# A change to a kernel

A Trainium2 kernel in Tile for eight cores. Each change is traced through the code before it is run; then its result is given, and at the end why.

## The inputs

From the reference program:

~~~python
kernel_name = 'mk_flamingo_gated_d1_seqx_r8_1c1614'
~~~

The reference program's inputs, by name, type and shape, before any split over the cores:

~~~text
x: bfloat16 [64, 128, 128]
ctx_512: bfloat16 [64, 77, 64]
g_xattn: bfloat16 [1]
g_ffn: bfloat16 [1]
L0_xattn_Wq: bfloat16 [128, 128]
L0_xattn_bq: bfloat16 [128]
L0_xattn_Wk: bfloat16 [64, 128]
L0_xattn_bk: bfloat16 [128]
L0_xattn_Wv: bfloat16 [64, 128]
L0_xattn_bv: bfloat16 [128]
L0_xattn_Wo: bfloat16 [128, 128]
L0_xattn_bo: bfloat16 [128]
L0_ffn_Wg: bfloat16 [128, 8]
L0_ffn_bg: bfloat16 [8]
L0_ffn_W1: bfloat16 [8, 128, 512]
L0_ffn_b1: bfloat16 [8, 512]
L0_ffn_W2: bfloat16 [8, 512, 128]
L0_ffn_b2: bfloat16 [8, 128]
~~~

## The kernel

This version passes the check below. Parts that the changes do not touch are left out, as marked.

~~~python
import numpy as np
import ml_dtypes
from concourse import mybir
AF = mybir.ActivationFunctionType
AL = mybir.AluOpType
BF = mybir.dt.bfloat16
F32 = mybir.dt.float32
LAT = {"T": 230, "V": 140, "S": 200, "G": 170, "D": 0}
HB = (0, 1, 3, 4, 5)
NT = 5
KV = 77
def input_shard_spec():
    ax = ("core_a", "core_b", "hbm")
    return {"x": (ax, None, None), "ctx_512": (ax, None, None)}
def _consts():
    c = np.zeros((128, 196), np.float32)
    c[:, :128] = np.eye(128)
    on = np.zeros((128, 20, 3), np.float32)
    for u in range(20):
        t = u % 5
        for r in range(128):
            row = 128 * t + r
            if row < 8 * KV:
                on[r, u, row // KV - HB[t]] = 1.0
    c[:, 128:188] = on.reshape(128, 60)
    for p in range(128):
        c[p, 188 + (p // 8) % 8] = 1.0
    return c.astype(ml_dtypes.bfloat16)
def _head_rows():
    c = np.zeros((16, 2, 640), np.float32)
    for hf in range(2):
        for r in range(8 * KV):
            c[8 * hf + r // KV, hf, r] = -1.0
    return c.astype(ml_dtypes.bfloat16)
class Lazy:
    def __init__(self, pool, shape, dtype, name, tag=None, bufs=None):
        self.args = (pool, shape, dtype, name, tag, bufs)
        self.tag = tag or name
        self.bufs = bufs
        self.t = None
    def __getitem__(self, k):
        if self.t is None:
            pool, shape, dtype, name, tag, bufs = self.args
# ... lines 44 to 61 stand in the diff
            deps = set()
            for k in o["r"]:
                if k in lastw:
                    deps.add(lastw[k])
                readers.setdefault(k, []).append(o["i"])
            for k in o["w"]:
                if k in lastw:
                    deps.add(lastw[k])
                for q in readers.get(k, ()):
                    if q != o["i"]:
                        deps.add(q)
                lastw[k] = o["i"]
                readers[k] = []
            deps.discard(o["i"])
            o["deps"] = deps
            o["lz"] = []
            for k in o["r"] + o["w"]:
                z = k[0] if isinstance(k, tuple) else k
                if isinstance(z, Lazy):
                    users.setdefault(z, []).append(o["i"])
                    if z not in o["lz"]:
                        o["lz"].append(z)
        self.users = users
        tail = [0.0] * len(self.ops)
        for o in reversed(self.ops):
            t = tail[o["i"]] + o["engs"][0][1] + LAT[o["engs"][0][0]]
            tail[o["i"]] = t
# ... lines 89 to 96 stand in the diff
        order = []
        given = {}
        def slot_time(z):
            ring = self.ring.setdefault(z.tag, [])
            if z in given or len(ring) < z.bufs:
                return 0.0
            old = ring[-z.bufs]
            t = 0.0
            for u in self.users.get(old, ()):
                if u not in fin:
# ... lines 107 to 117 stand in the diff
                    s = slot_time(z)
                    if s is None:
                        ok = False
                        break
                    t0 = max(t0, s)
                if not ok:
                    continue
                for k in o["r"] + o["w"]:
                    t0 = max(t0, avail.get(k, 0.0))
                pick = None
                for e, c in o["engs"]:
                    st = max(t0, self.free[e])
                    for d in o["deps"]:
                        l = LAT[eng_of[d]]
                        if eng_of[d] == e:
                            l = 0 if e == "T" else (130 if e == "V" else 60)
                        st = max(st, fin[d] + l)
                    if pick is None or st + c < pick[0] + pick[2]:
                        pick = (st, e, c)
                best.setdefault(pick[1], []).append((pick[0], -o["key"], i, pick[2]))
            assert best, "no op can be placed"
            e = min(best, key=lambda q: min(best[q])[0])
            s0 = min(best[e])[0]
            st, _, i, c = min((b for b in best[e] if b[0] <= s0 + slack), key=lambda b: (b[1], b[0]))
            fin[i] = st + c
            eng_of[i] = e
            self.free[e] = st + c
            for z in ops[i]["lz"]:
                if z not in given:
                    given[z] = True
# ... lines 148 to 162 stand in the diff
    nc = tc.nc
    V, S, G, T = nc.vector, nc.scalar, nc.gpsimd, nc.tensor
    ET = mybir.EngineType
    AX = mybir.AxisListType
    out = outs[0]
    x, ctx = ins["x"], ins["ctx_512"]
    from contextlib import ExitStack
    with ExitStack() as es:
        cp = es.enter_context(tc.sbuf_pool(name="cp", bufs=1))
        wp = es.enter_context(tc.sbuf_pool(name="wp", bufs=2))
        big = es.enter_context(tc.psum_pool(name="big", bufs=2))
        yps = es.enter_context(tc.psum_pool(name="yps", bufs=2))
        mps = es.enter_context(tc.psum_pool(name="mps", bufs=2))
        cst = cp.tile([128, 196], BF, name="cst")
        ctab = nc.inline_tensor(_consts(), name="ctab")
        htab = nc.inline_tensor(_head_rows(), name="htab")
        hneg = cp.tile([16, 2, 640], BF, name="hneg")
        xs = [cp.tile([128, 2, 128], BF, name=f"xs{g}") for g in range(4)]
        xv = x[:, :, :].rearrange("(g b) t d -> g (b t) d", g=4)
        cx = cp.tile([KV, 8, 64], BF, name="cx")
        wq = cp.tile([128, 128], BF, name="wq")
        wk = cp.tile([64, 128], BF, name="wk")
        wv = cp.tile([64, 128], BF, name="wv")
        wo = cp.tile([128, 128], BF, name="wo")
        bqk = cp.tile([128, 2], BF, name="bqk")
        bvc = cp.tile([128, 1], BF, name="bvc")
        gts = cp.tile([128, 2], BF, name="gts")
        bor = cp.tile([1, 128], BF, name="bor")
        wg = cp.tile([128, 8], BF, name="wg")
        wgb = cp.tile([128, 8], BF, name="wgb")
        wgp = cp.tile([128, 8], BF, name="wgp")
        b2s = cp.tile([8, 128], BF, name="b2s")
# ... lines 195 to 198 left out
        mK = cp.tile([128, 8, KV], BF, name="mK")
        ident = cst[:, 0:128]
        oV = cst[:, 128:188].rearrange("p (u j) -> p u j", u=20)
        xn = [cp.tile([128, 2, 128], BF, name=f"xn{g}") for g in range(4)]
        x2n = [cp.tile([128, 2, 128], BF, name=f"x2n{g}") for g in range(4)]
        kbd = [cp.tile([128, 2, 640], BF, name=f"kbd{g}") for g in range(4)]
        vbd = [cp.tile([128, 20, 3, 9], BF, name=f"vbd{g}") for g in range(4)]
        nhalf = cp.tile([128, 4], F32, name="nhalf")
        ones = cp.tile([128, 1], F32, name="ones")
        onr = cp.tile([1, 128], BF, name="onr")
        flg = cp.tile([128, 4], F32, name="flg")
        bad = cp.tile([1, 1], mybir.dt.int32, name="bad")
        W1 = ins["L0_ffn_W1"][:, :, :].rearrange("e d f -> d e f")
        W2 = ins["L0_ffn_W2"][:, :, :].rearrange("e (p c) d -> p e c d", c=4)
        def xload(g, eng):
            eng.dma_start(out=xs[g][:], in_=xv[g].rearrange("(p j) d -> p j d", j=2))
        def col(dst, n, eng):
            eng.dma_start(out=dst, in_=ins[n][:].unsqueeze(1))
        A = nc.sync
        xload(0, A)
        A.dma_start(out=cst[:], in_=ctab[:, :])
        A.dma_start(out=cx[:], in_=ctx[:, :, :].rearrange("b k c -> k b c"))
        A.dma_start(out=wk[:], in_=ins["L0_xattn_Wk"][:, :])
        A.dma_start(out=wq[:], in_=ins["L0_xattn_Wq"][:, :])
        col(bqk[:, 1:2], "L0_xattn_bk", A)
        col(bqk[:, 0:1], "L0_xattn_bq", A)
        A.dma_start(out=wv[:], in_=ins["L0_xattn_Wv"][:, :])
        xload(1, A)
        A.dma_start(out=gts[:, 0:1], in_=ins["g_xattn"][:].partition_broadcast(128))
        A.dma_start(out=gts[:, 1:2], in_=ins["g_ffn"][:].partition_broadcast(128))
        A.dma_start(out=wo[:], in_=ins["L0_xattn_Wo"][:, :])
        col(bvc[:], "L0_xattn_bv", A)
        A.dma_start(out=bor[:], in_=ins["L0_xattn_bo"][:].unsqueeze(0))
        xload(2, A)
        xload(3, A)
        A.dma_start(out=w1p[127:128, :, :], in_=ins["L0_ffn_b1"][:, :].unsqueeze(0))
        for e0 in (0, 4):
            es_ = slice(e0, e0 + 4)
            A.dma_start(out=w1[:, es_, :], in_=W1[:, es_, :])
            A.dma_start(out=w1b[:, es_, :], in_=ins["L0_ffn_W1"][es_, 127, :].partition_broadcast(128))
            A.dma_start(out=w2[:, es_, :, :], in_=W2[:, es_, :, :])
            if e0 == 0:
                A.dma_start(out=wgp[127:128, :], in_=ins["L0_ffn_bg"][:].unsqueeze(0))
                A.dma_start(out=wg[:], in_=ins["L0_ffn_Wg"][:, :])
# ... lines 243 to 258 stand in the diff
        bog = cp.tile([1, 128], BF, name="bog")
        ctR = cp.tile([64, 8, 3, KV], BF, name="ctR")
        qT = [cp.tile([128, 2, 2, 64], BF, name=f"qT{g}") for g in range(4)]
        x2 = [cp.tile([128, 2, 128], F32, name=f"x2{g}") for g in range(4)]
        x2T = [cp.tile([128, 2, 128], BF, name=f"x2T{g}") for g in range(4)]
        wgt = [cp.tile([128, 2, 8], F32, name=f"wgt{g}") for g in range(4)]
        acc0 = [cp.tile([128, 2, 128], F32, name=f"acc{g}") for g in range(4)]
        every = [cp.tile([128, 8, 256], BF, name=f"every{g}") for g in range(4)]
        o = [cp.tile([128, 2, 128], BF, name=f"o{g}") for g in range(4)]
# ... lines 268 to 280 stand in the diff
            op([("V", 20)], lambda e: e.memset(ones[:], 1.0), w=["ones"], pr=9e4)
            op([("V", 140)], lambda e: e.memset(onr[:], 1.0), w=["onr"], pr=9e4)
            for g in range(4):
                op([("G", 40)], lambda e, g=g: e.memset(x2n[g][:, :, 127:128], 1.0), w=[("x2n1", g)], pr=9e4)
                op([("G", 70)], lambda e, g=g: e.memset(kbd[g][:, :, 616:640], 0.0), w=[("kbdz", g)], pr=9e4)
# ... lines 286 to 300 stand in the diff
                op([("S", 564)], lambda e: e.copy(
                    ctR[:, b, 1:3, :], pt[:, :, 0:KV].unsqueeze(2).to_broadcast([64, 4, 2, KV])),
                    r=[pt], w=[("c1", q)], pr=pr)
            else:
                for rr in (1, 2):
                    op([("G", 420)], lambda e, rr=rr: e.tensor_copy(ctR[:, b, rr, :], ctR[:, b, 0, :]),
                       r=[("c0", q)], w=[("c1", q)], pr=pr)
        def layernorm(src, ks, dst, kd, ncol, eng, pr):
            st = W([128, 2, 6], F32, "st")
            mv = W([128, 2, 2], F32, "mv")
            ve = W([128, 2], F32, "ve")
            rs = W([128, 2], F32, "rs")
            for j in range(2):
                op([("V", 202)], lambda e, j=j: e.bn_stats(st[:, j, :], src[:, j, :]), r=ks(j), w=[(st, j)], pr=pr)
            for j in range(2):
                op([("V", 75)], lambda e, j=j: e.bn_aggr(mv[:, j, :], st[:, j, :]), r=[(st, j)], w=[(mv, j)], pr=pr)
            op([("V", 70)], lambda e: e.tensor_scalar(ve[:], mv[:, :, 1], 1e-5, None, op0=AL.add),
               r=[(mv, 0), (mv, 1)], w=[ve], pr=pr)
            op([("G", 664)], lambda e: e.tensor_tensor(rs[:], ve[:], nhalf[:, 0:2], AL.pow), r=[ve, "nhalf"], w=[rs], pr=pr + 2000)
            if eng[0][0] == "S":
                nb = W([128, 2], F32, "nb")
                op([("V", 70)], lambda e: e.scalar_tensor_tensor(
                    nb[:], mv[:, :, 0], -1.0, rs[:], op0=AL.mult, op1=AL.mult), r=[rs, (mv, 0), (mv, 1)], w=[nb], pr=pr)
                for j in range(2):
                    op(eng, lambda e, j=j: e.activation(
                        dst[:, j, 0:ncol], src[:, j, 0:ncol], AF.Identity, bias=nb[:, j : j + 1], scale=rs[:, j : j + 1]),
                        r=ks(j) + [rs, nb], w=[kd(j)], pr=pr)
                return
            for j in range(2):
                op(eng, lambda e, j=j: e.tensor_scalar(
# ... lines 331 to 344 stand in the diff
                    kbd[g][:, b, 0:616].rearrange("p (h k) -> p h k", h=8),
                    mK[:], kT[:, b, :].unsqueeze(1).to_broadcast([128, 8, KV]), AL.mult),
                    r=[kT, "mK", ("kbdz", g)], w=[("kbd", g, b)], pr=pr)
            xT = W([128, 2, 128], BF, "xT")
            pt = M([128, 2, 128], BF, "ptr")
# ... lines 350 to 378 stand in the diff
            pb = M([1, 128], F32, "pb")
            op([("T", 70)], lambda e: e.matmul(pb[:], bvc[:], wo[:], start=True, stop=True), r=["bvc", "wo"], w=[pb], pr=pr)
            bo1 = W([1, 128], F32, "bo1")
            op([("V", 202)], lambda e: e.tensor_tensor(bo1[:], pb[:], bor[:], AL.add), r=[pb, "bor"], w=[bo1], pr=pr)
            op([("V", 196)], lambda e: e.tensor_scalar(bog[:], bo1[:], tg[0:1, 0:1], None, op0=AL.mult), r=[bo1, "tg"], w=["bog"], pr=pr)
            op([("V", 163)], lambda e: e.tensor_scalar(wog[:], wo[:], tg[:, 0:1], None, op0=AL.mult), r=["wo", "tg"], w=["wog"], pr=pr)
# ... lines 385 to 413 stand in the diff
            mT = true_max(g) if safe else None
            P = []
            for u, (lo, hi) in enumerate(UN):
                n = hi - lo
                ps = Big([128, 2, 4, 128], F32, "ps")
                def scores(e, lo=lo, n=n, ps=ps):
                    for i in range(n):
# ... lines 421 to 441 stand in the diff
                k = 0
                for t in range(NT):
# ... lines 444 to 455 stand in the diff
            op([("V", 265)], lambda e: e.reciprocal(zr[:], po[:, :, :, 8]), r=[(po, 0), (po, 1)], w=[zr], pr=pr)
            A = W([128, 2, 16, 8], BF, "A")
            op([("V", 335)], lambda e: e.tensor_tensor(
                A[:], po[:, :, :, 0:8], zr[:].unsqueeze(3).to_broadcast([128, 2, 16, 8]), AL.mult),
                r=[(po, 0), (po, 1), zr], w=[A], pr=pr)
            if not safe:
                zc = W([128, 2, 16], F32, "zc")
                zb = W([128, 2, 16], F32, "zb")
                op([("V", 98)], lambda e: e.tensor_scalar(zc[:], po[:, :, :, 8], 1e-30, 1e30, op0=AL.max, op1=AL.min),
                   r=[(po, 0), (po, 1)], w=[zc], pr=pr)
                op([("V", 102)], lambda e: e.scalar_tensor_tensor(
                    zb[:], zc[:], 1.0, po[:, :, :, 8], op0=AL.mult, op1=AL.not_equal, accum_out=flg[:, g : g + 1]),
                    r=[(po, 0), (po, 1), zc], w=[zb, ("flg", g)], pr=pr)
# ... lines 469 to 483 stand in the diff
            pt2 = M([128, 2, 128], BF, "ptr2")
# ... lines 485 to 497 stand in the diff
            dl = W([128, 2, 8], F32, "dl")
            th = W([128, 2, 8], F32, "th")
            dn = W([128, 2, 8], F32, "dn")
            E = W([128, 2, 8], F32, "E")
            EM = W([128, 2, 8], F32, "EM")
            sm = W([128, 2], F32, "sm")
            s2 = W([128, 2], F32, "s2")
            den = W([128, 2], F32, "den")
            op([("V", 75)], lambda e: e.tensor_copy(lo[:], plg[:]), r=[plg], w=[lo], pr=pr)
            for j in range(2):
                op([("V", 73)], lambda e, j=j: e.max(mx[:, j, :], lo[:, j, :]), r=[lo], w=[(mx, j)], pr=pr)
            op([("V", 85)], lambda e: e.tensor_tensor(dl[:], lo[:], mx[:, :, 0:1].to_broadcast([128, 2, 8]), AL.subtract),
               r=[lo, (mx, 0), (mx, 1)], w=[dl], pr=pr)
            op([("S", 80)], lambda e: e.activation(th[:], dl[:], AF.Tanh, scale=0.5), r=[dl], w=[th], pr=pr)
            op([("V", 75)], lambda e: e.tensor_scalar(dn[:], th[:], -1.0, 1.0, op0=AL.mult, op1=AL.add), r=[th], w=[dn], pr=pr)
            op([("V", 170)], lambda e: e.reciprocal(dn[:], dn[:]), r=[dn], w=[dn], pr=pr)
            for j in range(2):
                op([("V", 85)], lambda e, j=j: e.scalar_tensor_tensor(
                    E[:, j, :], th[:, j, :], 1.0, dn[:, j, :], op0=AL.add, op1=AL.mult,
                    accum_out=sm[:, j : j + 1]), r=[th, dn], w=[(E, j), (sm, j)], pr=pr)
            for j in range(2):
                op([("V", 135)], lambda e, j=j: e.scalar_tensor_tensor(
                    EM[:, j, :], lo[:, j, :], mx[:, j, 1:2], E[:, j, :], op0=AL.is_ge, op1=AL.mult,
                    accum_out=s2[:, j : j + 1]), r=[lo, (mx, j), (E, j)], w=[(EM, j), (s2, j)], pr=pr)
            op([("V", 71)], lambda e: e.scalar_tensor_tensor(den[:], sm[:], 1e-8, s2[:], op0=AL.mult, op1=AL.add),
               r=[(sm, 0), (sm, 1), (s2, 0), (s2, 1)], w=[den], pr=pr)
            op([("V", 81)], lambda e: e.reciprocal(den[:], den[:]), r=[den], w=[den], pr=pr)
            op([("V", 95)], lambda e: e.scalar_tensor_tensor(
                wgt[g][:], EM[:], tg[:, 1:2], den[:].unsqueeze(2).to_broadcast([128, 2, 8]), op0=AL.mult, op1=AL.mult),
               r=[(EM, 0), (EM, 1), den, "tg"], w=[("wgt", g)], pr=pr)
            wb = W([128, 2, 8], BF, "wb")
            op([("V", 77)], lambda e: e.tensor_copy(wb[:], wgt[g][:]), r=[("wgt", g)], w=[wb], pr=pr)
# ... lines 530 to 543 stand in the diff
        def table_switch():
            op([("S", 1283)], lambda e: None, r=["table"], w=["gelu"], pr=9e4)
        def ffn(g):
            pr = 9000.0 * (3 - g)
            acc = acc0[g]
            H, YY = {}, {}
            def up(x):
# ... lines 551 to 560 stand in the diff
            def down(x):
                if x % 2 == 0:
                    YY[0] = Y([128, 2, 2, 128], F32, "py")
# ... lines 564 to 573 stand in the diff
                    dst, kd = (o[g], ("o", g, j)) if x == 7 else (acc, ("acc", g, j))
# ... lines 575 to 585 stand in the diff
                    every[g][:], o[g][:].rearrange("p j d -> p (j d)"), remote_sem=cc.sems[0], repeat="R p f -> S p R f"
                )
                cc.wait_inc(cc.sems[0], 16, acquire=[every[g][:]])
            nc.sync.dma_start(
                out=ov[g].rearrange("r (p j) d -> p r (j d)", j=2), in_=every[g][:]
            )
        avail = {"xs0": 2100, "cst": 2450, "cx": 2900, "wk": 3200, "wq": 3500, "bqk": 4250, "wv": 4600, "xs1": 4950,
                 "gts": 5600, "wo": 6000, "bvc": 6350, "bor": 6700, "xs2": 7100, "xs3": 7500, "b1": 7800,
                 "wg": 13500, "b2s": 18000}
# ... lines 595 to 640 stand in the diff
~~~

## The check

Each version is built for the chip and then run in the instruction-level simulator with its race detector on. The run must end, and the outputs must be finite and agree with the reference within bounds. A version can fail by a data race, a semaphore race, a deadlock, NaN or inf, wrong values, a read of memory that it has not written, or a refusal by the build. The simulator fills memory that was never written with NaN and refuses most reads of bytes that still belong to an earlier tile. Tile gives a tile its slot at its first write; tiles of one tag take their slots in the order in which the code first writes them, while other ready work may be reordered; a deadlock over slots is found when the kernel is built. The race detector takes semaphore waits and drains, with what follows from them, as order. Queue order serves between TensorE's matmuls and transposes, except in the row-tile case below; on another engine it does not order a compute instruction's write after an earlier compute instruction's read, whatever the distance. It also counts as data races, when nothing orders them, two engines on one PSUM bank and 32-partition quadrant, reads included; two matmuls from different row tiles of one tiling mode into one bank and quadrant; and two Pool instructions in which different Q7 cores both read or both write the same 16 partitions, the cores being counted from each operand's start partition. A wait on an engine's compute instruction covers its earlier compute instructions. Most reads of SBUF or PSUM bytes last written under another tensor's name are refused, padding included.

## Change 1, to the kernel above

~~~diff
--- before.py
+++ after.py
@@ -44,18 +44,21 @@
             self.t = pool.tile(shape, dtype, name=name, tag=self.tag, bufs=self.bufs)
         return self.t[k]
 class Plan:
-    def __init__(self, tc, engines):
-        self.tc, self.engines = tc, engines
+    def __init__(self, tc, engines, hw):
+        self.tc, self.engines, self.hw = tc, engines, hw
         self.free = {k: 0.0 for k in engines}
         self.done = {}
         self.ring = {}
         self.ops = []
         self.direct = False
+        self.serial = []
+        self.seg = 0
     def op(self, engs, fn, r=(), w=(), pr=0.0):
+        o = dict(engs=engs, fn=fn, r=list(r), w=list(w), pr=pr, i=len(self.ops), seg=self.seg)
         if self.direct:
-            fn(self.engines[engs[0][0]])
-            return
-        self.ops.append(dict(engs=engs, fn=fn, r=list(r), w=list(w), pr=pr, i=len(self.ops)))
+            self.serial.append(o)
+        else:
+            self.ops.append(o)
     def build(self):
         lastw, readers, users = {}, {}, {}
         for o in self.ops:
@@ -89,8 +92,16 @@
             for d in o["deps"]:
                 tail[d] = max(tail[d], t)
         for o in self.ops:
-            o["key"] = tail[o["i"]] + o["pr"]
-    def run(self, avail, slack=90.0):
+            o["key"] = 0.1 * tail[o["i"]] + o["pr"]
+    def run_serial(self, sem):
+        n = 0
+        for o in self.serial:
+            e = self.engines[o["engs"][0][0]]
+            if n:
+                e.wait_ge(sem, n)
+            n += 1
+            o["fn"](e).then_inc(sem, 1)
+    def run(self, avail, between, slack=90.0):
         self.build()
         ops, fin, eng_of = self.ops, {}, {}
         pending = set(range(len(ops)))
@@ -107,11 +118,17 @@
                     return None
                 t = max(t, fin[u] + LAT[eng_of[u]])
             return t
+        seg = 0
+        left = [sum(o["seg"] == q for o in ops) for q in range(self.seg + 1)]
         while pending:
+            if left[seg] == 0:
+                order.append((None, seg))
+                seg += 1
+                continue
             best = {}
             for i in pending:
                 o = ops[i]
-                if any(d not in fin for d in o["deps"]):
+                if o["seg"] != seg or any(d not in fin for d in o["deps"]):
                     continue
                 t0, ok = 0.0, True
                 for z in o["lz"]:
@@ -148,15 +165,28 @@
                     self.ring.setdefault(z.tag, []).append(z)
             pending.discard(i)
             order.append((i, e))
+            left[seg] -= 1
+        def issue(part):
+            with self.tc.manual_schedule(engines=set(self.hw)):
+                for i, e in part:
+                    ops[i]["fn"](self.engines[e])
+        part = []
         for i, e in order:
-            ops[i]["fn"](self.engines[e])
+            if i is None:
+                issue(part)
+                part = []
+                between(e)
+            else:
+                part.append((i, e))
+        issue(part)
         self.end = dict(self.free)
         import linecache
         for i, e in order:
+            if i is None:
+                print("LOG ----")
+                continue
             c = ops[i]["fn"].__code__
             print("LOG", e, round(fin[i]), c.co_firstlineno, linecache.getline(c.co_filename, c.co_firstlineno).strip()[:70], "W", [k if not isinstance(k, tuple) else k[1:] if not isinstance(k[0],Lazy) else k[0].args[3] for k in ops[i]["w"] if not isinstance(k,Lazy)])
-        self.ops = []
-        self.ring = {}
 def mm(*ns):
     return sum(max(27.0, 0.515 * n + 1) for n in ns)
 def kernel(tc, ins, outs):
@@ -243,16 +273,39 @@
                 A.dma_start(out=wgb[:], in_=ins["L0_ffn_Wg"][127, :].partition_broadcast(128))
         A.dma_start(out=b2s[:], in_=ins["L0_ffn_b2"][:, :])
         A.dma_start(out=hneg[:], in_=htab[:, :, :])
-        pl = Plan(tc, {"T": T, "V": V, "S": S, "G": G})
+        engs = (ET.PE, ET.Activation, ET.DVE, ET.Pool)
+        pl = Plan(tc, {"T": T, "V": V, "S": S, "G": G}, engs)
         op = pl.op
-        def W(shape, dtype, name, bufs=4):
-            return Lazy(wp, shape, dtype, name, bufs=bufs)
+        spare, need = {}, {}
+        class Spare:
+            def __init__(self, pool, shape, dtype, key, tag):
+                self.key, self.shape = key, shape
+                n = int(np.prod(shape[1:]))
+                if tag is not None:
+                    n = {"b": 1024, "y": 512, "m": 512 if dtype == F32 else 1024}[tag]
+                old = need.get(key, (None, 0))
+                need[key] = (pool, max(n, old[1]), dtype, tag)
+            def __getitem__(self, k):
+                n = int(np.prod(self.shape[1:]))
+                ap = spare[self.key][0 : self.shape[0], 0:n]
+                if len(self.shape) > 2:
+                    ax = "abcd"[: len(self.shape) - 1]
+                    ap = ap.rearrange(
+                        f"p ({' '.join(ax)}) -> p {' '.join(ax)}", **dict(zip(ax, self.shape[1:]))
+                    )
+                return ap[k]
+        def make(pool, shape, dtype, name, tag, bufs, key):
+            if pl.direct:
+                return Spare(pool, shape, dtype, key, tag)
+            return Lazy(pool, shape, dtype, name, tag=tag, bufs=bufs)
+        def W(shape, dtype, name, bufs=4, key=""):
+            return make(wp, shape, dtype, name, None, bufs, "r" + name + key)
         def M(shape, dtype, name):
-            return Lazy(mps, shape, dtype, name, tag="m", bufs=2)
+            return make(mps, shape, dtype, name, "m", 2, "m" + str(dtype))
         def Y(shape, dtype, name):
-            return Lazy(yps, shape, dtype, name, tag="y", bufs=2)
+            return make(yps, shape, dtype, name, "y", 2, "y")
         def Big(shape, dtype, name):
-            return Lazy(big, shape, dtype, name, tag="b", bufs=2)
+            return make(big, shape, dtype, name, "b", 2, "b")
         tg = cp.tile([128, 2], F32, name="tg")
         bqf = cp.tile([128, 2], F32, name="bqf")
         wog = cp.tile([128, 128], BF, name="wog")
@@ -268,13 +321,16 @@
         ov = out[:, :, :].rearrange("(r g b) t d -> g r (b t) d", r=8, g=4)
         def BIAS(g):
             return 60000.0 + 3000.0 * (3 - g)
+        def VP(g):
+            return 75000.0 + 3000.0 * (3 - g)
+        def PP(g):
+            return 90000.0 + 2000.0 * (3 - g)
         def shift(e, dst, src, col):
             if e is S:
-                e.activation(dst, src, AF.Identity, bias=col)
-            else:
-                e.tensor_scalar(dst, src, col, None, op0=AL.add)
+                return e.activation(dst, src, AF.Identity, bias=col)
+            return e.tensor_scalar(dst, src, col, None, op0=AL.add)
         def copy(e, dst, src):
-            (e.copy if e is S else e.tensor_copy)(dst, src)
+            return (e.copy if e is S else e.tensor_copy)(dst, src)
         def small_consts():
             op([("V", 20)], lambda e: e.memset(nhalf[:], -0.5), w=["nhalf"], pr=9e4)
             op([("S", 75)], lambda e: e.activation(tg[:], nhalf[:, 0:2], AF.Tanh), r=["nhalf"], w=["tg"], pr=9e4)
@@ -286,15 +342,16 @@
             op([("G", 640)], lambda e: e.tensor_copy(mK[:], cst[:, 188:196].unsqueeze(2).to_broadcast([128, 8, KV])),
                r=["cst"], w=["mK"], pr=9e4)
             for g in range(4):
-                op([("G", 270)], lambda e, g=g: e.tensor_copy(vbd[g][:, :, :, 8], oV), r=["cst"], w=[("vbd1", g)], pr=BIAS(g))
+                op([("G", 270)], lambda e, g=g: e.tensor_copy(vbd[g][:, :, :, 8], oV), r=["cst"], w=[("vbd1", g)], pr=VP(g))
             op([("V", 70)], lambda e: e.tensor_copy(bqf[:], bqk[:]), r=["bqk"], w=["bqf"], pr=9e4)
         def context(q):
             pt = M([64, 4, 80], BF, "pctx")
             b = slice(4 * q, 4 * q + 4)
-            pr = BIAS(2 * q)
+            pr = PP(2 * q)
             def tr(e):
                 for i in range(4):
-                    e.transpose(pt[:, i, 0:KV], cx[:, 4 * q + i, :], ident[0:KV, 0:KV])
+                    z = e.transpose(pt[:, i, 0:KV], cx[:, 4 * q + i, :], ident[0:KV, 0:KV])
+                return z
             op([("T", mm(80, 80, 80, 80))], tr, r=["cx", "cst"], w=[pt], pr=pr)
             op([("V", 225)], lambda e: e.tensor_copy(ctR[:, b, 0, :], pt[:, :, 0:KV]), r=[pt], w=[("c0", q)], pr=pr)
             if q == 0:
@@ -331,14 +388,14 @@
                     dst[:, j, 0:ncol], src[:, j, 0:ncol], mv[:, j, 0:1], rs[:, j : j + 1],
                     op0=AL.subtract, op1=AL.mult), r=ks(j) + [rs, (mv, j)], w=[kd(j)], pr=pr)
         def prep(g):
-            pr = BIAS(g)
+            pr = PP(g)
             q = g // 2
-            layernorm(xs[g], lambda j: [f"xs{g}"], xn[g], lambda j: ("xn", g, j), 128, [("V", 223)] if g == 0 else [("S", 250)], pr)
+            layernorm(xs[g], lambda j: [f"xs{g}"], xn[g], lambda j: ("xn", g, j), 128, [("V", 223)], pr)
             pk = M([128, 2, KV], F32, "pk")
             op([("T", mm(154))], lambda e: e.matmul(pk[:], wk[:], ctR[:, 2 * g : 2 * g + 2, 0, :], start=True, stop=True),
                r=["wk", ("c0", q)], w=[pk], pr=pr)
             kT = W([128, 2, KV], BF, "kT")
-            op([("V", 285), ("S", 275)], lambda e: shift(e, kT[:], pk[:], bqf[:, 1:2]),
+            op([("V", 285), ("S", 275)] if g < 1 else [("V", 285)], lambda e: shift(e, kT[:], pk[:], bqf[:, 1:2]),
                r=[pk, "bqf"], w=[kT], pr=pr)
             for b in range(2):
                 op([("V", 390)] if g < 2 else [("G", 1303)], lambda e, b=b: e.tensor_tensor(
@@ -350,29 +407,29 @@
             for j in range(2):
                 op([("T", mm(128))], lambda e, j=j: e.transpose(pt[:, j, :], xn[g][:, j, :], ident),
                    r=["cst", ("xn", g, j)], w=[(pt, j)], pr=pr)
-            op([("V", 198), ("S", 265)], lambda e: copy(e, xT[:], pt[:]), r=[(pt, 0), (pt, 1)], w=[xT], pr=pr)
-            pq = M([128, 2, 2, 64], F32, "pq")
+            op([("V", 198), ("S", 265)] if g < 1 else [("V", 198)], lambda e: copy(e, xT[:], pt[:]), r=[(pt, 0), (pt, 1)], w=[xT], pr=pr)
+            pq = Y([128, 2, 2, 64], F32, "pq")
             op([("T", mm(256))], lambda e: e.matmul(
                 pq[:].rearrange("p j b c -> p (j b c)"), wq[:], xT[:].rearrange("p j c -> p (j c)"), start=True, stop=True),
                 r=["wq", xT], w=[pq], pr=pr)
-            op([("S", 358), ("V", 392)], lambda e: shift(e, qT[g][:].rearrange("p b j c -> p j b c"), pq[:], bqf[:, 0:1]), r=[pq, "bqf"], w=[("qT", g)], pr=pr)
+            op([("S", 358), ("V", 392)] if g < 2 else [("V", 392)], lambda e: shift(e, qT[g][:].rearrange("p b j c -> p j b c"), pq[:], bqf[:, 0:1]), r=[pq, "bqf"], w=[("qT", g)], pr=pr)
             pv = Y([128, 20, 24], F32, "pv")
-            def vmm(e, b):
+            def vmm(e, b, hf):
                 cr = ctR[:, 2 * g + b, :, :].rearrange("p r k -> p (r k)")
+                for t in range(NT):
+                    k0 = (128 * t) % KV
+                    c0 = (8 * hf + HB[t]) * 8
+                    e.matmul(
+                        pv[:, (b * 2 + hf) * 5 + t, :], cr[:, k0 : k0 + 128], wv[:, c0 : c0 + 24],
+                        start=True, stop=True,
+                    )
+            for b in range(2):
                 for hf in range(2):
-                    for t in range(NT):
-                        k0 = (128 * t) % KV
-                        c0 = (8 * hf + HB[t]) * 8
-                        e.matmul(
-                            pv[:, (b * 2 + hf) * 5 + t, :], cr[:, k0 : k0 + 128], wv[:, c0 : c0 + 24],
-                            start=True, stop=True,
-                        )
-            for b in range(2):
-                op([("T", 300)], lambda e, b=b: vmm(e, b), r=["wv", ("c0", q), ("c1", q)], w=[(pv, b)], pr=pr)
+                    op([("T", 160)], lambda e, b=b, hf=hf: vmm(e, b, hf), r=["wv", ("c0", q), ("c1", q)], w=[(pv, b, hf)], pr=VP(g))
             op([("V", 569)], lambda e: e.tensor_tensor(
                 vbd[g][:, :, :, 0:8], pv[:].rearrange("p u (j d) -> p u j d", j=3),
                 oV.unsqueeze(3).to_broadcast([128, 20, 3, 8]), AL.mult),
-                r=["cst", (pv, 0), (pv, 1)], w=[("vbd", g)], pr=pr)
+                r=["cst"] + [(pv, b, hf) for b in range(2) for hf in range(2)], w=[("vbd", g)], pr=VP(g))
         def late_consts():
             pr = BIAS(0)
             op([("S", 75)], lambda e: e.activation(tg[:], gts[:], AF.Tanh), r=["gts"], w=["tg"], pr=pr)
@@ -385,29 +442,31 @@
             op([("V", 73)], lambda e: e.tensor_tensor(wgp[0:127, :], wg[0:127, :], wgb[0:127, :], AL.subtract),
                r=["wg"], w=["wgp"], pr=pr)
             for x in range(8):
-                op([("V", 335), ("G", 1105)], lambda e, x=x: e.tensor_tensor(
+                op([("G", 1105)] if x > 2 else [("V", 335), ("G", 1105)], lambda e, x=x: e.tensor_tensor(
                     w1p[0:127, x, :], w1[0:127, x, :], w1b[0:127, x, :], AL.subtract),
                     r=[("w1", x)], w=[("w1p", x)], pr=-1000 * x)
         UN = ((0, 4), (4, 8), (8, 10))
         def true_max(g):
-            mT = wp.tile([16, 2, 128], BF, name="mT")
+            mT = W([16, 2, 128], BF, "mT")
             for b in range(2):
-                mx = wp.tile([128, 16], BF, name="mm")
+                mx = W([128, 16], BF, "mmax")
                 for hf in range(2):
                     sl = slice(64 * hf, 64 * hf + 64)
-                    pm = big.tile([128, 2, 512], F32, tag="b", bufs=2, name="pm")
-                    for q in range(2):
-                        T.matmul(
-                            pm[:, q, 0:308], qT[g][sl, b, :, :].rearrange("p j c -> p (j c)"),
-                            kbd[g][sl, b, 308 * q : 308 * q + 308], start=True, stop=True,
-                        )
-                    V.tensor_reduce(
+                    pm = Big([128, 2, 512], F32, "pm")
+                    def rows(e, sl=sl, pm=pm, b=b):
+                        for q in range(2):
+                            z = e.matmul(
+                                pm[:, q, 0:308], qT[g][sl, b, :, :].rearrange("p j c -> p (j c)"),
+                                kbd[g][sl, b, 308 * q : 308 * q + 308], start=True, stop=True,
+                            )
+                        return z
+                    op([("T", 0)], rows)
+                    op([("V", 0)], lambda e, hf=hf, pm=pm, mx=mx: e.tensor_reduce(
                         mx[:, 8 * hf : 8 * hf + 8].rearrange("p (q h) -> p q h", q=2),
-                        pm[:, :, 0:308].rearrange("p q (h k) -> p q h k", h=4), AX.X, AL.max,
-                    )
-                pt = mps.tile([16, 128], BF, tag="m", bufs=2, name="pmt")
-                T.transpose(pt[:], mx[:], ident)
-                V.tensor_copy(mT[:, b, :], pt[:])
+                        pm[:, :, 0:308].rearrange("p q (h k) -> p q h k", h=4), AX.X, AL.max))
+                pt = M([16, 128], BF, "pmt")
+                op([("T", 0)], lambda e, pt=pt, mx=mx: e.transpose(pt[:], mx[:], ident))
+                op([("V", 0)], lambda e, pt=pt, b=b: e.tensor_copy(mT[:, b, :], pt[:]))
             return mT
         def attn(g, safe):
             pr = BIAS(g)
@@ -421,21 +480,22 @@
                         b, t = divmod(lo + i, 5)
                         for hf in range(2):
                             sl = slice(64 * hf, 64 * hf + 64)
-                            e.matmul(
+                            z = e.matmul(
                                 ps[:, hf, i, :], kbd[g][sl, b, 128 * t : 128 * t + 128],
                                 qT[g][sl, b, :, :].rearrange("p j c -> p (j c)"), start=True, stop=not safe,
                             )
                             if safe:
-                                e.matmul(
+                                z = e.matmul(
                                     ps[:, hf, i, :], hneg[:, hf, 128 * t : 128 * t + 128], mT[:, b, :],
                                     start=False, stop=True,
                                 )
+                    return z
                 bs = sorted({(lo + i) // 5 for i in range(n)})
-                op([("T", n * 80)], scores, r=[("qT", g)] + [("kbd", g, b) for b in bs], w=[ps, "scores"], pr=pr)
-                pe = W([128, 2, 4, 128], BF, "pe", bufs=6)
+                op([("T", n * 80)], scores, r=[("qT", g)] + [("kbd", g, b) for b in bs], w=[ps, "scores"], pr=PP(g))
+                pe = W([128, 2, 4, 128], BF, "pe", bufs=6, key=str(u))
                 op([("S", 50 + 0.833 * 256 * n)], lambda e, n=n, ps=ps, pe=pe: e.activation(
                     pe[:, :, 0:n, :], ps[:, :, 0:n, :], AF.Exp, scale=float(1 / np.sqrt(8.0))),
-                    r=[ps], w=[pe, "table"], pr=pr)
+                    r=[ps], w=[pe, "table"], pr=PP(g) + 1000)
                 P.append(pe)
             po = Y([128, 2, 16, 9], F32, "po")
             def av(e, b):
@@ -444,12 +504,13 @@
                     for hf in range(2):
                         u = b * 5 + t
                         h0 = 8 * hf + HB[t]
-                        e.matmul(
+                        z = e.matmul(
                             po[:, b, h0 : h0 + 3, :], P[u // 4][:, hf, u % 4, :],
                             vbd[g][:, (b * 2 + hf) * 5 + t, :, :], start=(k == 0), stop=(k == 9),
                             skip_group_check=True,
                         )
                         k += 1
+                return z
             for b in range(2):
                 op([("T", 310)], lambda e, b=b: av(e, b), r=[P[b], P[b + 1], ("vbd", g), ("vbd1", g)], w=[(po, b)], pr=pr)
             zr = W([128, 2, 16], F32, "zr")
@@ -469,15 +530,17 @@
             pt = M([128, 2, 2, 64], BF, "pat")
             def at(e):
                 for b in range(2):
-                    e.transpose(pt[:, b, :, :].rearrange("p j c -> p (j c)"), A[:, b, :, :].rearrange("p h d -> p (h d)"), ident)
+                    z = e.transpose(pt[:, b, :, :].rearrange("p j c -> p (j c)"), A[:, b, :, :].rearrange("p h d -> p (h d)"), ident)
+                return z
             op([("T", mm(128, 128))], at, r=[A], w=[pt], pr=pr)
             AT = W([128, 2, 2, 64], BF, "AT")
-            op([("V", 198), ("S", 265)], lambda e: copy(e, AT[:], pt[:].rearrange("p b j c -> p j b c")), r=[pt], w=[AT], pr=pr)
+            op([("V", 198)], lambda e: copy(e, AT[:], pt[:].rearrange("p b j c -> p j b c")), r=[pt], w=[AT], pr=pr)
             pw = M([128, 2, 128], F32, "pw")
             def proj(e):
                 for j in range(2):
                     e.matmul(pw[:, j, :], AT[:, j, :, :].rearrange("p b c -> p (b c)"), wog[:], start=True, stop=False)
-                    e.matmul(pw[:, j, :], onr[:], bog[:], start=False, stop=True)
+                    z = e.matmul(pw[:, j, :], onr[:], bog[:], start=False, stop=True)
+                return z
             op([("T", mm(128, 128, 128, 128))], proj, r=[AT, "wog", "bog", "onr"], w=[pw], pr=pr)
             op([("V", 335)], lambda e: e.tensor_tensor(x2[g][:], pw[:], xs[g][:], AL.add), r=[pw, f"xs{g}"], w=[("x2", g)], pr=pr)
             layernorm(x2[g], lambda j: [("x2", g)], x2n[g], lambda j: ("x2n", g, j), 127, [("V", 256)], pr)
@@ -485,13 +548,14 @@
             for j in range(2):
                 op([("T", mm(128))], lambda e, j=j: e.transpose(pt2[:, j, :], x2n[g][:, j, :], ident),
                    r=["cst", ("x2n", g, j), ("x2n1", g)], w=[(pt2, j)], pr=pr)
-            op([("V", 198), ("S", 265)], lambda e: copy(e, x2T[g][:], pt2[:]), r=[(pt2, 0), (pt2, 1)], w=[("x2T", g)], pr=pr)
+            op([("V", 198)], lambda e: copy(e, x2T[g][:], pt2[:]), r=[(pt2, 0), (pt2, 1)], w=[("x2T", g)], pr=pr)
         def gate(g):
             pr = BIAS(g) - 2000
             plg = M([128, 2, 8], F32, "plg")
             def lg(e):
                 for j in range(2):
-                    e.matmul(plg[:, j, :], x2T[g][:, j, :], wgp[:], start=True, stop=True)
+                    z = e.matmul(plg[:, j, :], x2T[g][:, j, :], wgp[:], start=True, stop=True)
+                return z
             op([("T", 60)], lg, r=[("x2T", g), "wgp"], w=[plg], pr=pr)
             mx = W([128, 2, 8], F32, "mx")
             lo = W([128, 2, 8], F32, "lo")
@@ -530,14 +594,16 @@
             pwt = M([8, 2, 128], BF, "pwt")
             def wtr(e):
                 for j in range(2):
-                    e.transpose(pwt[:, j, :], wb[:, j, :], ident)
+                    z = e.transpose(pwt[:, j, :], wb[:, j, :], ident)
+                return z
             op([("T", mm(128, 128))], wtr, r=[wb], w=[pwt], pr=pr)
             wT = W([8, 2, 128], BF, "wT")
             op([("V", 198)], lambda e: e.tensor_copy(wT[:], pwt[:]), r=[pwt], w=[wT], pr=pr)
             pb2 = M([128, 2, 128], F32, "pb2")
             def bb(e):
                 for j in range(2):
-                    e.matmul(pb2[:, j, :], wT[:, j, :], b2s[:], start=True, stop=True)
+                    z = e.matmul(pb2[:, j, :], wT[:, j, :], b2s[:], start=True, stop=True)
+                return z
             op([("T", mm(128, 128))], bb, r=[wT, "b2s"], w=[pb2], pr=pr)
             op([("V", 335)], lambda e: e.tensor_tensor(acc0[g][:], pb2[:], x2[g][:], AL.add),
                r=[pb2, ("x2", g)], w=[("acc", g, 0), ("acc", g, 1)], pr=pr)
@@ -551,10 +617,11 @@
                 ph = Big([128, 4, 256], F32, "ph")
                 def u(e):
                     for c in range(4):
-                        e.matmul(
+                        z = e.matmul(
                             ph[:, c, :], w1p[:, x, c::4], x2T[g][:].rearrange("p j c -> p (j c)"),
                             start=True, stop=True,
                         )
+                    return z
                 op([("T", mm(256, 256, 256, 256))], u, r=[("x2T", g), ("w1p", x), "b1", "scores"], w=[ph], pr=pr)
                 h = H[x] = W([128, 4, 256], BF, "h", bufs=4)
                 op([("S", 904)], lambda e: e.activation(h[:], ph[:], AF.Gelu_apprx_tanh), r=[ph, "gelu"], w=[h], pr=pr)
@@ -564,10 +631,11 @@
                 py, ei, h = YY[0], x % 2, H[x]
                 def d(e, j):
                     for c in range(4):
-                        e.matmul(
+                        z = e.matmul(
                             py[:, ei, j, :], h[:, c, 128 * j : 128 * j + 128], w2[:, x, c, :],
                             start=(c == 0), stop=(c == 3),
                         )
+                    return z
                 for j in range(2):
                     op([("T", mm(128, 128, 128, 128))], lambda e, j=j: d(e, j), r=[h, ("w2", x)], w=[(py, ei, j)], pr=pr)
                 for j in range(2):
@@ -575,11 +643,14 @@
                     op([("V", 263)], lambda e, j=j, dst=dst: e.scalar_tensor_tensor(
                         dst[:, j, :], py[:, ei, j, :], wgt[g][:, j, x : x + 1], acc[:, j, :],
                         op0=AL.mult, op1=AL.add), r=[(py, ei, j), ("wgt", g), ("acc", g, j)], w=[kd], pr=pr)
-            up(0)
+            for x in range(2):
+                up(x)
+            yield
             for x in range(8):
-                if x < 7:
-                    up(x + 1)
                 down(x)
+                if x < 6:
+                    up(x + 2)
+            yield
         def send(g):
             with tc.collective(replica_groups=[list(range(8))], shared_outs=[every[g][:]], sems=1) as cc:
                 cc.remote_dma_broadcast_einops(
@@ -595,46 +666,54 @@
         for x in range(8):
             avail[("w1", x)] = 11500 if x < 4 else 17000
             avail[("w2", x)] = 13500 if x < 4 else 19000
-        engs = (ET.PE, ET.Activation, ET.DVE, ET.Pool)
         small_consts()
         context(0)
         prep(0)
-        prep(1)
+        context(1)
+        for g in (1, 2, 3):
+            prep(g)
         late_consts()
-        attn(0, False)
-        attn(1, False)
-        context(1)
-        prep(2)
-        prep(3)
-        attn(2, False)
-        attn(3, False)
+        for g in range(4):
+            attn(g, False)
         for g in range(4):
             gate(g)
+        pf = M([1, 4], F32, "pf")
+        reg = []
+        def check(e):
+            e.tensor_reduce(bad[:], pf[:], AX.X, AL.max)
+            reg.append(nc.values_load(bad[:], engines=engs))
+        op([("T", 30)], lambda e: e.matmul(pf[:], ones[:], flg[:], start=True, stop=True),
+           r=["ones"] + [("flg", g) for g in range(4)], w=[pf], pr=90000)
+        op([("V", 80)], check, r=[pf], w=["bad"], pr=90000)
         table_switch()
-        ffn(0)
-        ffn(1)
-        with tc.manual_schedule(engines=set(engs)):
-            pl.run(avail)
-        print("PLAN1", pl.end)
-        pf = mps.tile([1, 4], F32, tag="m", bufs=2, name="pf")
-        T.matmul(pf[:], ones[:], flg[:], start=True, stop=True)
-        V.tensor_reduce(bad[:], pf[:], AX.X, AL.max)
-        rv = nc.values_load(bad[:], engines=engs, min_val=0, max_val=128 * 32)
-        pl.direct = True
-        with tc.If(rv > 0):
+        F = [ffn(g) for g in range(4)]
+        next(F[0])
+        next(F[0])
+        n0 = len(pl.ops)
+        next(F[1])
+        early = pl.ops[n0:]
+        pl.seg = 1
+        next(F[1])
+        for g in (0, 1):
+            op([("G", 2000)], lambda e, g=g: send(g), r=[("o", g, 0), ("o", g, 1)], w=["pool"], pr=0)
+        for g in (2, 3):
+            next(F[g])
+            next(F[g])
+            op([("G", 2000)], lambda e, g=g: send(g), r=[("o", g, 0), ("o", g, 1)], w=["pool"], pr=0)
+        def redo(k):
+            pl.direct = True
             for g in range(4):
                 attn(g, True)
                 gate(g)
-            ffn(0)
-            ffn(1)
-        pl.direct = False
-        send(0)
-        send(1)
-        with tc.manual_schedule(engines=set(engs)):
-            ffn(2)
-            pl.run({})
-            send(2)
-            ffn(3)
-            pl.run({})
-            send(3)
-        print("PLAN2", pl.end)
+            for _ in ffn(0):
+                pass
+            pl.serial.extend(early)
+            pl.direct = False
+            with tc.If(reg[0] > 0):
+                for key, (pool, n, dtype, tag) in need.items():
+                    spare[key] = pool.tile([128, n], dtype, name=key.replace(".", ""), tag=tag or key, bufs=2 if tag else 1)
+                sem = tc.alloc_semaphore("redo")
+                with tc.tile_critical(name="redo"):
+                    pl.run_serial(sem)
+        pl.run(avail, redo)
+        print("PLAN", pl.end)
~~~

### Trace

1. The diff, hunk by hunk.
 - `Plan`: gains `hw`, `serial`, `seg`. `op` sends direct ops to `serial`. The key becomes `0.1 * tail + pr`.
 - `run_serial`: one semaphore, with `wait_ge(sem, n)` before each op and `then_inc(sem, 1)` on it.
 - `run`: segments, `issue(part)` under `manual_schedule`, `between` at each boundary.
 - `Spare`, `make`, `need`: direct-mode tiles. SBUF tags are the `key`; PSUM tags are "m", "y", "b".
 - `pq` moves from `M` to `Y`. `vmm` is split by `hf`. Engine choices are narrowed and priorities changed.
 - `true_max` becomes ops. Bodies now return `z`.
 - `ffn` becomes a generator that issues two `up` calls before its first `yield`.
 - The driver: `check`, `early`, segment 1, `redo`, one `run`.

2. Does every serial op return an instruction for `.then_inc`? `scores`, `av`, `at`, `proj`, `lg`, `wtr`, `bb`, `u`, `d` and `rows` all end in `return z`. `copy` returns its call, and the printed lambdas return theirs. `table_switch`, whose lambda gives None, is not called in `redo`. `check` returns nothing but runs through `issue`, which ignores the value. Closed.

3. Semaphore order in `run_serial`. The first op has no wait and brings 1; the second waits for 1 and brings 2; a middle op with n=100 waits for 100. Every increment sits on the engine instruction, and the PSUM page of the Trainium skill states that engine-attached updates fire on completion. Only one op is in flight, so each value can be met by one increment alone. Operations inside the critical section are therefore ordered across engines, PSUM banks included.

4. Boundary of segments. `left` has two entries. When segment 0 is empty, `(None, 0)` is appended once; segment 1 ends with `pending` empty. So `between(0)` runs once. `check` belongs to segment 0 (`pl.seg = 1` is set later), so `reg[0]` exists when `redo` reads it, `issue(part)` having been called first.

5. Spare sizes. "b" is 1024 fp32, 4096 B, two banks; `ps` is 2*4*128 = 1024, `pm` 2*512 = 1024, `ph` 4*256 = 1024. "y" is 512 fp32: `po` 2*16*9 = 288, `py` 2*2*128 = 512. "m" is 512 fp32 or 1024 bf16, 2048 B each. The PSUM total is 2*2 + 2*1 + 2*1 = 8 banks, and the spares use the same tags, so no bank is added. `need` is filled by the `attn`, `gate` and `ffn(0)` calls before the allocation loop. The SBUF spares have their own `r...` tags; some other SBUF tiles are not printed, so no total is formed.

6. Are bytes of the spares read before being written? Serial order follows creation order: `rows` then reduce, `mx` halves at hf=0 and 1, transpose, `mT` for b=0 and 1, then `scores`. Keys "rpe0", "rpe1", "rpe2" keep the three `pe` tiles apart, which `av` needs since it reads all of them. `mmax` is renamed away from gate's `mx`. `ffn(0)` in direct mode holds two `h` at once: up(0) and up(1) both write key "rh", one tile, before down(0) reads `H[0]`. `H[0]` and `H[1]` would name the same bytes, so down(0) would take expert 1's activation. The `h` line passes `W([128, 4, 256], BF, "h", bufs=4)` without a `key`. That is a wrong-value fault, but only if the If is taken, with a flag raised by `flg`; whether the test inputs do so is not shown, and `setup_float32` suggests ordinary draws.

7. What does `early` hold? `next(F[1])` runs with `pl.direct` False, so up(0) and up(1) of group 1 make `ph = Big(...)` as `Lazy` tiles of tag "b", `bufs=2`. `early = pl.ops[n0:]` holds four ops: two `u` and two Gelu. They run in segment 0 and again through `pl.serial.extend(early)` in `redo`. The second run goes through the same closures: `ph[:, c, :]` finds `self.t` already set and returns the same two tiles. So both `ph` tiles have accessors inside the critical section.

8. Which tiles need a "b" slot in `redo`? `spare["b"]` is created by `pool.tile([128, n], dtype, ..., tag=tag or key, bufs=2 if tag else 1)` in pool `big`, tag "b". It is a third tile beside `ph` F1/0 and `ph` F1/1. Its first write is `pm` in `rows` of `attn(0, True)`, near the head of the critical section.

9. Question: can the two `ph` tiles be released before that write? A tile's release depends on all of its accessors. The last accessors of `ph` F1/0 and F1/1 are the `early` matmuls and Gelus, at the end of `serial`, in the same `tile_critical`. The critical section is one unit for scheduling. The unit needs a "b" slot to start; the two slots are held by `ph` F1/0 and F1/1; both are freed only after the unit. That is a cycle of slots.

10. Does segment order save it? The plan's `users` counts only `pl.ops`, so the planner believes both `ph` are free after their segment 0 Gelu. If some other "b" tile of segment 0, such as an `up(7)` of group 0, is first written after them, that tile too waits for a slot held until `redo`, so the cycle comes earlier. If they are the last, the spare is the one that waits. Both placements end in the cycle, and it does not depend on whether the If is taken at run time, since the block is scheduled at build.

11. Remaining tags. `early` touches no "m" or "y" tile, so the two "m" spares and the "y" spare get slots once segment 0's tiles are released; `pf` ends with `check`. The `h` tiles of `early` stay alive for down(0) and down(1) in segment 1 anyway, and the SBUF spare for `h` has its own tag "rh", so no cycle arises there. `bad` and `flg` are written before `check`.

12. Weighing. The shared "rh" bytes give wrong values only when the repair branch runs. The "b" slots are certain on every schedule: three live tiles over two slots, with the spare's write and the last use of both `ph` tiles in one unit. The forecast is that the build reports a deadlock over slots before any simulation. What is uncertain is whether a tile used again so late would instead be refused as a released tile.

Verdict before the run: it deadlocks (chance of passing: 13 in 100).

### Result

The version deadlocked.

~~~text
concourse.bass_interp.DeadlockException: Deadlock detected!
Tile b_1117 (needed by I-2482, InstNoOp from kernel.py::716) is waiting for a slot of tag 'b' (without tag= or offset=, a tile's tag is its name) of pool 'big' (bufs=2); all of that tag's slots are held by ph_1004, ph_986.
If the tiles on a line above must be live at the same time, raise bufs= for their tag or give some of them another tag.
Core 0, ins I-1145, BassTileCriticalSection from kernel.py::716 deadlocked waiting for instruction I-2482, InstNoOp from kernel.py::716 to complete in instruction I-1145
Core 0, ins I-2483, InstDrain from kernel.py::716 deadlocked waiting for instruction I-1145, BassTileCriticalSection from kernel.py::716 to complete in instruction I-2483
Core 0, ins I-2487, InstNoOp from kernel.py::716 deadlocked waiting for 
~~~

## Trying a fix

Steps 7 to 9 hold: `b_1117` is `spare["b"]`, and `ph_1004` and `ph_986` are the tiles `pl.serial.extend(early)` replays. A repair can replay those ops on the spare while keeping their `h` tiles. Step 6's shared "rh" is mended too. The message is cut.

~~~diff
--- before.py
+++ after.py
@@ -624,5 +624,5 @@
                     return z
                 op([("T", mm(256, 256, 256, 256))], u, r=[("x2T", g), ("w1p", x), "b1", "scores"], w=[ph], pr=pr)
-                h = H[x] = W([128, 4, 256], BF, "h", bufs=4)
+                h = H[x] = W([128, 4, 256], BF, "h", bufs=4, key=str(x % 2))
                 op([("S", 904)], lambda e: e.activation(h[:], ph[:], AF.Gelu_apprx_tanh), r=[ph, "gelu"], w=[h], pr=pr)
             def down(x):
@@ -708,4 +708,8 @@
             for _ in ffn(0):
                 pass
+            for q in early:
+                for z in q["lz"]:
+                    if z.tag == "b":
+                        z.t = Spare(big, z.args[1], F32, "b", "b")
             pl.serial.extend(early)
             pl.direct = False
~~~

The two `ph` tiles now end with segment 0, so the section needs one of the two "b" slots. The replayed ops run one at a time, so one spare serves both, and group 1's `h` tiles are still rewritten. Keys "rh0" and "rh1" hold both activations at a cost of 2048 more bytes per partition. The pool total is not printed. A second fault in the sends or the registers could have been hidden; passing is likelier than not. Chance of passing: 70 in 100.

The patched version was refused by the build.

~~~text
ValueError: tc.If if_I-1114: instruction I-3567 in arm block tile_context_88_test_kernel_if_I-1114_false executes on engine SP, but the condition value is only available on Activation, DVE, PE, Pool — engines without the condition value skip the If's arms entirely, so this work would never execute and anything synchronizing with it would deadlock at the join. Make the condition value available on SP (e.g. values_load(..., engines=...) or alloc_registers(..., engines=...) that include it), or move this work out of the If.
~~~

### A second try, on top of the first

The first try's slot deadlock is no longer reported; a refusal that it hid now shows. The message says that I-3567, in the arm block ending in `_false`, executes on SP. It says that the condition value is only on Activation, DVE, PE and Pool. Those four are `engs`, which change 1 passes in `nc.values_load(bad[:], engines=engs)`. The printed body of the If issues nothing on `nc.sync`, so the SP instruction likely comes from the new `tile_critical`. The repair can give SP the value, since an engine without it skips both arms. The load is the place: the section keeps its form, and `pl` keeps its four engines for `manual_schedule`. This is the only `values_load` printed.

~~~diff
--- before.py
+++ after.py
@@ -682,5 +682,5 @@
         def check(e):
             e.tensor_reduce(bad[:], pf[:], AX.X, AL.max)
-            reg.append(nc.values_load(bad[:], engines=engs))
+            reg.append(nc.values_load(bad[:], engines=engs + (ET.SP,)))
         op([("T", 30)], lambda e: e.matmul(pf[:], ones[:], flg[:], start=True, stop=True),
            r=["ones"] + [("flg", g) for g in range(4)], w=[pf], pr=90000)
~~~

SP loads `bad` after the `tensor_reduce` that writes it and then takes the same arm as the others, so the build's condition is met. The load comes after the input transfers and before the sends, so SP waits on nothing behind itself. SP lies outside the set of `manual_schedule`, as it already does for the output transfer in `send`. The first run ended before simulation, so a race or wrong value in the section or the sends could still show. Chance of passing: 72 in 100.

The patched version passed the check.

The run confirms that giving SP the condition value meets the build's demand, and the simulated run passes, though not on a chip. It does not show which work put SP in the arm, or whether the repair branch ran, so key "rh0"/"rh1" is unproven. The patch cures both faults and makes SP wait for `bad`.

## Why change 1 failed

The rule at work in the first message is that a slot held by a live tile cannot be given out. A critical section is one unit for scheduling, so in a section without `done=` a tile used inside it keeps its slot until the section ends. The section can be placed only if the earlier tiles still live through it and the new tiles first written in it fit the slots of each tag together. Here the replay kept `ph_1004` and `ph_986` in both slots of tag "b", and `b_1117` needed a third.

Before the change nothing was replayed. `attn`, `gate`, `ffn(0)` and `ffn(1)` ran directly inside the If and made fresh tiles there.

The second fault has its own rule, given by the second message: an engine without the condition value skips the arms entirely, so each engine with an instruction in an arm must hold that value. The old load named the same four engines, and the old If was accepted. Its body had no `tile_critical` and no semaphore of its own, so the section is the likely source of the SP work. No message names that source.

On a chip. The build stops while the instructions are being ordered, so no program exists and nothing reaches a chip.

The trace in hindsight. Steps 7 to 9 decided it.

One detail in step 6 is false: "`mmax` is renamed away from gate's `mx`". The removed line had `name="mm"`; `mx` was only the variable. Step 11 is false where it says that `bad` is written before `check`: `check` itself writes it, by `e.tensor_reduce(bad[:], pf[:], AX.X, AL.max)`, and then loads it. Neither slip bears on the slots.

The numbers recount correctly: 8 PSUM banks, four early ops, two segments.

The result settles step 10's choice: the spare waits, not a later segment 0 tile. It also settles step 12's doubt, since no released-tile refusal came first.

The trace did not ask which engines take part in the If. Step 4 found that `reg[0]` exists in time, but not that SP lacked it, and the build refused that once the slots were free.

The wrong-value fault that step 6 found is mended in the patched version: `up(0)` and `up(1)` of the serial `ffn(0)` now write two keys. No result shown tests it alone.

To carry over. When recorded ops are replayed inside a critical section, count under each tag the earlier tiles that the replayed ops or any later op still use, add the new tiles first written in that section, and compare the sum with `bufs`. When the section stands in an If, check also that each engine with work in an arm has the condition value.
